# A change to a kernel

A Trainium2 kernel in raw Bass. Each change is traced through the code before it is run; then its result is given, and at the end why.

## The inputs

From the reference program:

~~~python
kernel_name = 'mk_gnn_ffn_d2_gnn_r16_ad7b88'
~~~

The reference program's inputs, by name, type and shape:

~~~text
x: float32 [6250, 256]
src: int32 [100000]
dst: int32 [100000]
edge_weight: float32 [100000]
L0_gnn_W: float32 [256, 256]
L0_gnn_bias: float32 [256]
L0_gnn_gamma: float32 [256]
L0_gnn_beta: float32 [256]
L0_ffn_attention_mask: float32 [8, 1, 1, 256]
L0_ffn_wr: float32 [256, 1]
L0_ffn_br: float32 [1]
L0_ffn_w1: float32 [256, 1024]
L0_ffn_b1: float32 [1024]
L0_ffn_w2: float32 [1024, 256]
L0_ffn_b2: float32 [256]
L1_gnn_W1: float32 [256, 256]
L1_gnn_b1: float32 [256]
L1_gnn_W2: float32 [256, 256]
L1_gnn_b2: float32 [256]
L1_gnn_eps: float32 [1]
L1_gnn_offset: float32 [256]
L1_gnn_scale: float32 [256]
L1_ffn_Wr: float32 [256, 8]
L1_ffn_br: float32 [8]
L1_ffn_ln_g: float32 [8, 256]
L1_ffn_ln_b: float32 [8, 256]
L1_ffn_W1: float32 [8, 256, 1024]
L1_ffn_b1: float32 [8, 1024]
L1_ffn_W2: float32 [8, 1024, 256]
L1_ffn_b2: float32 [8, 256]
~~~

## The kernel

This version passes the check below. Parts that the changes do not touch are left out, as marked.

~~~python
from contextlib import ExitStack, contextmanager
import concourse.bass as bass
from concourse import mybir
ALU = mybir.AluOpType
ACT = mybir.ActivationFunctionType
AX = mybir.AxisListType
F32 = mybir.dt.float32
I32 = mybir.dt.int32
U32 = mybir.dt.uint32
F32R = mybir.dt.float32r
BF16 = mybir.dt.bfloat16
P = 128
D = 256
KD = D // P
N = 6250
NT = -(-N // P)
NLAST = N - (NT - 1) * P
E = 100000
EP = 125
EJ = E // EP
GC = 20
NG = EJ // GC
EG = 5
BLK = 6 * GC
NBLK = -(-EJ // BLK)
RUN = 8
TP, TB = 50, 25
# ... lines 28 to 33 left out
GB = 16
GSEM = 4
STEPS = CHUNKS // GB
BANK = 512
GROUP = 7
GROUPS = NT // GROUP
TOPK = max(1, int(0.5 * N)) - 1
NE = 8
HM = 1024
MT = 2 * P
UNITS = -(-NT // 2)
MTILES = (2 * NT * P + NE * (MT - 1)) // MT
SC = MTILES * MT // P
MIN_PAIRS = 2 * NT * P // (2 * MT)
PEELED = 4
# ... lines 49 to 53 left out
        self.engine, self.sem, self.base, self.n = engine, sem, 0, 0
# ... lines 55 to 66 left out
def wait(engine, sem, value):
    if not (isinstance(value, int) and value <= 0):
        engine.wait_ge(sem, value)
def build(nc, x, src, dst, edge_weight, g0_w, g0_bias, g0_gamma, g0_beta, f0_wr, f0_br, f0_w1, f0_b1, f0_w2, f0_b2,
          g1_w1, g1_b1, g1_w2, g1_b2, g1_eps, g1_offset, g1_scale, m_wr, m_br, m_g, m_b, m_w1, m_b1, m_w2, m_b2, out):
    dram = lambda name, shape, dt=F32: nc.dram_tensor(name, shape, dt, kind="Internal").ap()
    table = [dram("table0", (NT * P, D)), dram("table1", (NT * P, D))]
    records = dram("records", (2 * RECORDS,))
# ... lines 75 to 81 stand in the diff
    with ctx:
        def sem(name):
            return ctx.enter_context(nc.semaphore(name))
        def sb(name, shape, dt=F32, at=None):
            return (at or ctx).enter_context(nc.sbuf_tensor(name, shape, dt))
        s = Steps(nc.vector, sem("vector_step"))
        dma_open = sem("indirect_dma_open")
        psum = ctx.enter_context(nc.psum_tensor("psum", [P, 8, BANK], F32))
        X = sb("X", [P, NT + 1, D])
        ident = sb("ident", [P, P])
        columns = sb("columns", [P, P])
        before = sb("before", [P, P])
        ones = sb("ones", [P, P])
        ones_last = sb("ones_last", [P, P])
        part = sb("part", [P, 1])
        chunk_tile = sb("chunk_tile", [1, 7 * P], I32)
        stats = sb("stats", [P, NT, 6])
        moments = sb("moments", [P, NT, 2])
        rstd = sb("rstd", [P, NT])
# ... lines 101 to 109 stand in the diff
            pe.matmul(to, a_hi, b_hi, start=first, stop=False)
            pe.matmul(to, a_hi, b_lo, start=False, stop=False)
            return pe.matmul(to, a_lo, b_hi, start=False, stop=last)
        def row(of, t):
            return of[:, bass.ds(t, 1), :].rearrange("p a d -> p (a d)")
        def group_rows(of, g):
            return of[:, bass.ts(g, GROUP), :]
# ... lines 117 to 152 left out
        with ExitStack() as scope, nc.Block() as block:
# ... lines 154 to 156 left out
            fields = here("fields", [P, 2, EJ])
# ... lines 158 to 168 left out
            total = here("total", [P, TP])
# ... lines 170 to 195 left out
            zero = to_row[:].rearrange("p u j q -> p (u j q)")
# ... lines 197 to 199 left out
            x_loaded = sem("x_loaded")
# ... lines 201 to 207 stand in the diff
            COLUMNS_KEPT, GROUPS_KEPT, RUNS_KNOWN = 1, 2, 3
            hi_kept, lo_kept, bases_moved = sem("base_hi_kept"), sem("base_lo_kept"), sem("bases_moved")
            map_ready, map_moved = sem("map_ready"), sem("map_moved")
            spread_ready, edges_spread, placed = sem("spread_ready"), sem("edges_spread"), sem("placed")
# ... lines 212 to 216 left out
            stored = [sem(f"xn_stored{u}") for u in range(4)]
            ROW_PIECES, STATS_PER, XN_FROM, XN_PER = 4, 7, 9, 2
# ... lines 219 to 230 left out
            def _(sp):
# ... lines 232 to 235 left out
                sp.dma_start(X[:, 0:NT - 1, :], by_node(x)).then_inc(x_loaded, 16)
# ... lines 237 to 245 stand in the diff
                sp.dma_start(hot[EP + 1:EP + 2, :, :], base_lo[0:TP, :]).then_inc(bases_moved, 16)
# ... lines 247 to 251 left out
                for t in range(NT):
                    sp.wait_ge(xn_ready, t + 1)
                    sp.dma_start(table[0][t * P:(t + 1) * P, :], xn[:, t % 4, :]).then_inc(stored[t % 4], 16)
                for u in range(2):
                    sp.wait_ge(scattered[u], 16 * RUNS_D * (NG // 2))
# ... lines 257 to 263 stand in the diff
                pool.iota(small_i[:, 0:P], [[1, P]], base=0, channel_multiplier=0).then_inc(iota_done, 1)
# ... lines 265 to 269 left out
                pool.wait_ge(records_clear, 16)
                def scatter(g):
                    if g % EG == 0:
                        pool.wait_ge(placed, g // EG + 1)
# ... lines 274 to 276 left out
                    pool.sem_inc(dma_open, 1)
# ... lines 278 to 284 left out
            def _(dve):
                dve.memset(X[:, NT - 1:NT + 1, :], 0.0).then_inc(pads_set, 1)
# ... lines 287 to 317 left out
                for t in range(NT):
                    dve.tensor_scalar(hot[0:EP, t, :], tile_b[0:EP, :], float(t), None, ALU.is_equal).then_inc(hot_done, 1)
# ... lines 320 to 335 left out
                dve.tensor_copy(total[0:NG, :], psum[0:NG, 2, 0:TP]).then_inc(counts_kept, 1)
# ... lines 337 to 342 left out
                dve.tensor_scalar(run_slot[0:NG, 0:NT], first_run[0:NG, :], float(RUN), None, ALU.mult).then_inc(counts_kept, 1)
# ... lines 344 to 352 left out
                for bank, n in ((4, 4 * BLK), (5, EJ - 4 * BLK)):
                    at = slice((bank - 4) * 4 * BLK, (bank - 4) * 4 * BLK + n)
                    dve.tensor_tensor(base_lo[0:TP, at], psum[0:TP, bank, 0:n], base_hi[0:TP, at], ALU.subtract).then_inc(lo_kept, 1)
# ... lines 356 to 365 left out
                def place_runs(k):
                    n = chunk_groups(k)
                    dve.wait_ge(edges_spread, k + 1)
                    of = psum[:, 7, 0:n * 2 * (NT + 1)].rearrange("p (g e) -> p g e", g=n)
# ... lines 370 to 375 left out
                    dve.scalar_tensor_tensor(place[:, EG * k:EG * k + n, :], run_no[:].unsqueeze(1).to_broadcast([P, n, RUNS_D]), float(RUN),
                                             moved[:, 0:n, :], ALU.mult, ALU.add).then_inc(placed, 1)
                spread_edges(0)
                s(dve.tensor_tensor(passed, chunk_no[:].unsqueeze(2).to_broadcast([P, 7, NT]),
                                    upto[:].unsqueeze(1).to_broadcast([P, 7, NT]), ALU.is_ge))
                s(dve.tensor_reduce(chunk_tile_f[:], passed, AX.X, ALU.add))
# ... lines 382 to 388 stand in the diff
                    dve.tensor_reduce(slot_i[0:EP, u, :], psum[0:EP, 2 * u:2 * u + 2, 0:GC * TB].rearrange("p b (j t) -> p j b t", t=TB),
                                      AX.XY, ALU.max).then_inc(slots_read, 1)
                for g in range(NG):
# ... lines 392 to 407 left out
                    for q in range(ROW_PIECES):
                        of = slice(q * GC // ROW_PIECES, (q + 1) * GC // ROW_PIECES)
                        shape = [EP, GC // ROW_PIECES, P]
                        dve.tensor_tensor(to_row[0:EP, u, of, :], row_i[0:EP, u, of].unsqueeze(2).to_broadcast(shape),
                                          columns[0:EP, :].unsqueeze(1).to_broadcast(shape), ALU.is_equal).then_inc(to_row_ready, 1)
# ... lines 413 to 424 left out
            def _(act):
# ... lines 426 to 428 left out
                for g in range(NG):
# ... lines 430 to 440 left out
                    for t in tiles_in(g):
                        if t >= 4:
                            act.wait_ge(stored[t % 4], 16 * (t // 4))
                        act.activation(xn[:, t % 4, :], row(X, t), ACT.Identity, bias=minus_mean[:, t:t + 1],
                                       scale=rstd[:, t:t + 1]).then_inc(xn_ready, 1)
            @block.tensor
            def _(pe):
# ... lines 448 to 461 left out
                pe.matmul(psum[0:NG, 2, 64:64 + TP], before[0:NG, 0:NG], total[0:NG, :], start=True, stop=True).then_inc(counts_made, 1)
                pe.matmul(psum[:, 3, 0:TP], ones[0:NG, :], total[0:NG, :], start=True, stop=True).then_inc(counts_made, 1)
# ... lines 464 to 511 left out
        A = AT[:].rearrange("p k n -> p (k n)").rearrange("p (t d) -> p t d", d=D)
        node_stats = sb("node_stats", [P, KD, NT + 1, 6], at=graph)
        complete = sb("complete", [1, STEPS], at=graph)
        finished = sb("finished", [1, STEPS + 1], at=graph)
# ... lines 516 to 520 left out
        with ExitStack() as scope, nc.Block() as block:
# ... lines 522 to 530 left out
            def _(sp):
                by_chunk = records[0:2 * TRASH].rearrange("(c w) -> c w", w=2 * P)
                for b in range(7):
                    sp.dma_start(rows[0:rows_of(b), b, :], by_chunk[b * P:b * P + rows_of(b), :]).then_inc(rows_in[b // 4], 16)
                sp.wait_ge(ends_made, 4)
                sp.wait_ge(weights_made, 2)
                for of, to in zip((source, local, weight), kept_fields):
                    sp.dma_start(to, of[:]).then_inc(fields_out, 16)
                sp.wait_ge(fields_out, 48)
            @block.tensor
            def _(pe):
                for b in range(7):
                    if b % 4 == 0:
                        pe.wait_ge(rows_in[b // 4], 64 if b == 0 else 48)
                    for f in range(2):
                        ins = pe.transpose(psum[:, 2 * f + b // 4, b % 4 * P:b % 4 * P + rows_of(b)],
                                           rows[0:rows_of(b), b, :].rearrange("p (q f) -> p f q", f=2)[:, f, :],
                                           ident[0:rows_of(b), 0:rows_of(b)])
                    if b in (3, 6):
                        ins.then_inc(turned, 1)
            @block.vector
            def _(dve):
                for h, (lo, hi) in enumerate(HALVES):
                    dve.wait_ge(turned, h + 1)
                    if h:
                        dve.wait_ge(ends_made, 2)
                    n = hi - lo
                    s(dve.tensor_copy(code_i[:, 0:n], psum[:, h, 0:n]))
                    dve.tensor_scalar(source[:, lo:hi], code_i[:, 0:n], 7, None, ALU.logical_shift_right).then_inc(ends_made, 1)
                    s(dve.tensor_scalar(local_i[:, 0:n], code_i[:, 0:n], P - 1, None, ALU.bitwise_and))
                    dve.tensor_copy(local[:, lo:hi], local_i[:, 0:n]).then_inc(ends_made, 1)
            @block.scalar
            def _(act):
                for h, (lo, hi) in enumerate(HALVES):
                    act.wait_ge(turned, h + 1)
                    act.copy(weight[:, lo:hi], psum[:, 2 + h, 0:hi - lo]).then_inc(weights_made, 1)
# ... lines 567 to 715 left out
                added = sem(name + "added")
# ... lines 717 to 731 left out
                def _(sp):
                    tiles_of.load(sp)
                @block.gpsimd
                def _(pool):
                    for n in range(STEPS):
                        u = n % 2
                        for g in range(GROUPS_OF):
                            if n >= 2:
                                pool.wait_ge(pairs_summed, ((n - 2) * GB + (g + 1) * GSEM) // 2)
                            pool.sem_inc(dma_open, 1)
                            for j in range(g * GSEM, (g + 1) * GSEM):
                                pool.indirect_dma_start(
                                    got[:, u, j, :], None, rows,
                                    bass.IndirectOffsetOnAxis(ap=source[:, n * GB + j:n * GB + j + 1].bitcast(U32), axis=0)
                                ).then_inc(gathered[u][g], 16)
# ... lines 747 to 874 left out
                self.ring = sb(name + "ring", [P, groups, GROUP, D], at=scope)
# ... lines 876 to 918 left out
        with ExitStack() as scope, nc.Block() as block:
# ... lines 920 to 931 left out
            def _(sp):
                for to, of in ((gamma, g0_gamma), (beta, g0_beta), (bias, g0_bias)):
                    sp.dma_start(to[:], of).then_inc(params, 16)
                sp.dma_start(wr[:], f0_wr.partition_broadcast(P)).then_inc(params, 16)
                sp.dma_start(f0_br_row[:], f0_br.partition_broadcast(P)).then_inc(params, 16)
                token.load(sp)
                sp.wait_ge(params, 80)
            @block.scalar
            def _(act):
                act.wait_ge(var_ready, 2)
                act.activation(root[:], root[:], ACT.Sqrt).then_inc(root_ready, 1)
                token.split_high(act)
                row_root(act, 3)
                def turn_out(g, u, again):
                    for m in range(GROUP):
                        act.wait_ge(turn.turned, g * GROUP + (m + 1))
                        act.copy(AT[:, :, bass.ds((g * GROUP + m) * P, P)], psum[:, m, 0:D].rearrange("p (k n) -> p k n", k=KD)
                                 ).then_inc(turn.out, 1)
                over_groups(act, turn_out)
            @block.gpsimd
            def _(pool):
                token.split_low(pool)
                def residual(g, u, again):
                    pool.wait_ge(turn.ready, g + 1)
                    pool.tensor_tensor(group_rows(X, g), group_rows(X, g), turn.ring[:, u, :, :], ALU.add).then_inc(ring_used, 1)
                over_groups(pool, residual)
            @block.tensor
            def _(pe):
                pe.wait_ge(diagonal_ready, 1)
                for v in range(2):
                    for k in range(KD):
                        ins = pe.matmul(psum[:, 7, v * D + k * P:v * D + (k + 1) * P], ones[:], diagonal[:, v, k, :],
                                        start=True, stop=True)
                ins.then_inc(coef_rows, 1)
                pe.wait_ge(params, 80)
                over_groups(pe, lambda g, u, again: [turn.turn(pe, g, u, m, u or again) for m in range(GROUP)])
            @block.vector
            def _(dve):
# ... lines 970 to 987 left out
                for g in range(GROUPS):
                    h, own = A[:, g * GROUP:(g + 1) * GROUP, :], X[:, g * GROUP:(g + 1) * GROUP, :]
# ... lines 990 to 1010 left out
        class TopK:
            STEPS = 36
# ... lines 1013 to 1082 left out
        with ExitStack() as scope, nc.Block() as block:
# ... lines 1084 to 1091 left out
            made, made_out = sem("f0_made"), sem("f0_made_out")
            QUARTER = HB * MT // 4
# ... lines 1094 to 1096 left out
            def rounds(engine, start, work):
                def at(n, u):
                    def part(d):
                        if isinstance(n, int) and not 0 <= n + d < UNITS:
                            return None
                        return n + d, (u + d) % 2
# ... lines 1103 to 1116 left out
            def _(pe):
                def work(n, searching, part):
# ... lines 1119 to 1144 left out
            def _(act):
                def work(n, searching, part):
# ... lines 1147 to 1150 left out
                    if part(1):
                        m, u = part(1)
                        wait(act, made, 2 * (m - 1))
                        for q in range(4):
# ... lines 1155 to 1159 left out
                            of = slice(q * QUARTER, (q + 1) * QUARTER)
# ... lines 1161 to 1171 left out
            def _(pool):
                def work(n, searching, part):
                    if part(2):
                        m, u = part(2)
                        pool.wait_ge(x_hi_ready, m + 1)
                        pool.tensor_tensor(xt_lo[:, u, :, :], AT[:, :, bass.ts(m, MT)], xt_hi[:, u, :, :],
                                           ALU.subtract).then_inc(x_ready, 1)
                    if part(1):
                        m, u = part(1)
                        for q in range(4):
                            of = slice(q * QUARTER, (q + 1) * QUARTER)
                            pool.wait_ge(h_hi, 4 * m + (q + 1))
                            pool.tensor_tensor(ht_lo[:, u, of], ht[:, of], ht_hi[:, u, of], ALU.subtract).then_inc(h_split, 1)
                rounds(pool, -2, work)
            @block.vector
            def _(dve):
                topk.search(dve, s)
                with s.loop(0, GROUPS, 2) as g:
                    for m in range(GROUP):
                        t = g * GROUP + m
                        own = row(X, t).rearrange("p (k n) -> p k n", k=KD)
                        dve.wait_ge(made_out, t + 1)
                        ins = dve.scalar_tensor_tensor(own, AT[:, :, bass.ts(t, P)], mw[:, bass.ds(t, 1)], own, ALU.mult, ALU.add)
                    s(ins)
                    for m in range(GROUP):
                        ins = dve.bn_stats(row(stats, g * GROUP + m), row(X, g * GROUP + m))
                    s(ins)
                row_moments(dve, s)
# ... lines 1200 to 1202 left out
        with ExitStack() as scope, nc.Block() as block:
# ... lines 1204 to 1206 left out
            stored = sem("t1_stored")
# ... lines 1208 to 1210 left out
            def _(sp):
                sp.dma_start(eps1[:], g1_eps.partition_broadcast(P)).then_inc(eps_in, 16)
                for to, of in zip((source, local, weight), kept_fields):
                    sp.dma_start(to[:], of).then_inc(fields_in, 16)
                def store(g, u, again):
                    sp.wait_ge(turn.ready, g + 1)
                    sp.dma_start(table_rows[:, bass.ts(g, GROUP), :], turn.ring[:, u, :, :]).then_inc(stored, 16)
                each_group(store)
                sp.wait_ge(stored, 16 * GROUPS)
                sp.wait_ge(eps_in, 16)
                sp.wait_ge(fields_in, 48)
            @block.scalar
            def _(act):
                row_root(act, 4)
                act.wait_ge(eps_ready, 1)
                def keep_own(g, u, again):
                    act.wait_ge(turn.ready, g + 1)
                    act.activation(A[:, g * GROUP:(g + 1) * GROUP, :], turn.ring[:, u, :, :], ACT.Copy, scale=eps1[:, 0:1])
                each_group(keep_own)
            @block.vector
            def _(dve):
                dve.wait_ge(eps_in, 16)
                dve.tensor_scalar(eps1[:], eps1[:], 1.0, None, ALU.add).then_inc(eps_ready, 1)
                row_rstd(dve, s, 1e-5, 4)
                each_group(lambda g, u, again: turn.normalise(dve, g, u))
# ... lines 1236 to 1238 left out
        with ExitStack() as scope, nc.Block() as block:
            here = lambda what, shape, dt=F32: sb("r_" + what, shape, dt, scope)
            C = 2 * NT
# ... lines 1242 to 1244 left out
            logit, work, work2 = here("logit", [P, NT, NE]), here("work", [P, NT, NE]), here("work2", [P, NT, NE])
# ... lines 1246 to 1248 left out
            expo, total = here("expo", [P, NT, NE]), here("total", [P, NT])
            prob = here("prob", [P, NT, 2])
            sums = here("sums", [P, NE, C + 1])
            keep = here("keep", [P, NE, C + 1])
            upto = here("upto", [P, NE, C + 1])
# ... lines 1254 to 1266 stand in the diff
            kept = sem("r_kept")
# ... lines 1268 to 1274 stand in the diff
                sp.dma_start(br[:], m_br.partition_broadcast(P)).then_inc(params, 16)
                table_rows = expert_table.rearrange("(t p) d -> p t d", p=P)
                def keep_rows(g, u, again):
# ... lines 1278 to 1284 stand in the diff
                             allow_slow_non_contiguous=True).then_inc(map_out, 16)
                sp.wait_ge(map_out, 16)
                sp.dma_start(expert[:], expert_row.rearrange("(a p) -> a p", a=1)).then_inc(map_in, 16)
                sp.wait_ge(map_in, 16)
            @block.scalar
            def _(act):
# ... lines 1291 to 1301 left out
                act.activation(expo[:].rearrange("p t e -> p (t e)"), work[:].rearrange("p t e -> p (t e)"),
# ... lines 1303 to 1308 stand in the diff
                def score(g, m):
# ... lines 1310 to 1321 left out
                flat = hot[:].rearrange("p t k e -> p (t k e)")
                for h in range(2):
                    part_of = flat[:, h * NT * NE:(h + 1) * NT * NE]
# ... lines 1325 to 1337 stand in the diff
                row_rstd(dve, s, 1e-5, 5)
# ... lines 1339 to 1342 left out
                s(dve.reciprocal(pick[:], root2[:]))
                s(dve.tensor_tensor(rstd[:], rstd[:], pick[:], ALU.mult))
                each_group(lambda g, u, again: turn.normalise(dve, g, u))
                s(dve.memset(keep[:], 1.0))
                s(dve.memset(keep[:, :, 0:1], 0.0))
# ... lines 1348 to 1353 stand in the diff
                wide = lambda a: a.unsqueeze(2).to_broadcast([P, NT, NE])
                s(dve.tensor_tensor(logit[:], psum[:, 7, 0:NT * NE].rearrange("p (t e) -> p t e", e=NE), wide(root2[:]), ALU.mult))
                s(dve.tensor_tensor(logit[:], logit[:], br[:].unsqueeze(1).to_broadcast([P, NT, NE]), ALU.add))
                def best(k, scores):
                    s(dve.tensor_reduce(top[:, :, k], scores[:], AX.X, ALU.max))
# ... lines 1359 to 1362 left out
                    s(dve.tensor_tensor(hot[:, :, k, :], numbers, wide(pick[:]), ALU.is_equal))
                best(0, logit)
                s(dve.scalar_tensor_tensor(work[:], hot[:, :, 0, :], -1e30, logit[:], ALU.mult, ALU.add))
                best(1, work)
                dve.engine_nop().then_inc(hot_ready, 1)
# ... lines 1368 to 1373 stand in the diff
                                      psum[:, 5 + h, 0:NT * NE].rearrange("p (c e) -> p e c", e=NE)))
                s(dve.tensor_tensor_scan(upto[:].rearrange("p e c -> p (e c)"), keep[:].rearrange("p e c -> p (e c)"),
                                         sums[:].rearrange("p e c -> p (e c)"), 0.0, ALU.mult, ALU.add))
                s(dve.tensor_scalar(ntile_i[:], upto[:, :, C], float(MT - 1), None, ALU.add))
# ... lines 1378 to 1391 left out
                s(dve.tensor_scalar(slot_part[:], slot[:], 7, None, ALU.logical_shift_right))
                s(dve.tensor_copy(slot_hi[:], slot_part[:]))
                def hots(g, u, again):
                    if again:
# ... lines 1396 to 1403 stand in the diff
                                      ALU.is_equal).then_inc(hots_ready, 1)
                over_groups(dve, hots)
                s(dve.tensor_scalar(past[:], tiles_upto[:], part[:, 0:1], None, ALU.is_le))
                s(dve.tensor_reduce(exp_f[:], past[:], AX.X, ALU.add))
                dve.tensor_scalar(exp_i[:], exp_f[:], float(NE - 1), None, ALU.min).then_inc(map_ready, 1)
# ... lines 1409 to 1423 stand in the diff
                loaded = here(what, shape)
# ... lines 1425 to 1427 left out
            w1, w1_lo = loaded_and_low("w1", [P, 2, KD * HM])
# ... lines 1429 to 1435 stand in the diff
            ht = here("ht", [P, HB * MT])
            ht_hi, ht_lo = here("ht_hi", [P, 2, HB * MT], F32R), here("ht_lo", [P, 2, HB * MT], F32R)
# ... lines 1438 to 1443 left out
            w2_hi_ready, w2_ready = sem("e_w2_hi"), sem("e_w2_ready")
# ... lines 1445 to 1451 stand in the diff
                    def part(d):
                        if isinstance(n, int) and n + d < 0 or d >= left:
                            return None
                        return n + d, (u + d) % 2
                    return part
                pairs = engine.value_load(tile_pairs[0:1, 0:1], min_val=MIN_PAIRS - PEELED, max_val=MTILES // 2 - PEELED)
# ... lines 1458 to 1467 left out
            def uses(m, u, count):
                return (m - u) * (count // 2)
            @block.sync
            def _(sp):
                def work(part):
                    if part(3):
                        m, u = part(3)
                        one = expert_of(sp, m)
                        wait(sp, hid, HB * (m - 1))
                        sp.dma_start(w1[:, u, :], m_w1[one, :, :, :].rearrange("a p k n -> p (a k n)")).then_inc(w1_in[u], 16)
                    if part(2):
                        m, u = part(2)
                        one = expert_of(sp, m)
                        wait(sp, made, 2 * (m - 1))
                        sp.dma_start(w2[:, u, :], m_w2[one, :, :, :].rearrange("a p k n -> p (a k n)")).then_inc(w2_in[u], 16)
                sp.dma_start(gain[:], m_g.rearrange("e p k -> p e k")).then_inc(params, 16)
# ... lines 1484 to 1493 stand in the diff
                        wait(pool, rows_in[u], uses(m, u, 32))
                        pool.tensor_copy(nodes[:, u, :], node_of[:, bass.ds(2 * m, 2)]).then_inc(nodes_ready, 1)
                        pool.wait_ge(nodes_ready, m + 1)
                        pool.sem_inc(dma_open, 1)
                        for j in range(2):
# ... lines 1499 to 1505 stand in the diff
                    if part(1):
# ... lines 1507 to 1509 left out
                        for b in range(HB):
                            wait(pe, hid_out, m * HB + (b - 3))
# ... lines 1512 to 1517 left out
                    if part(2):
                        m, u = part(2)
                        pe.wait_ge(rows_in[u], uses(m, u, 32) + 32)
                        wait(pe, x_ready, m - 1)
# ... lines 1522 to 1526 left out
                    if part(0):
# ... lines 1528 to 1530 left out
                        for j in range(2):
                            wait(pe, made_out, 2 * m + (j - 1))
# ... lines 1533 to 1540 left out
            def _(dve):
                def work(part):
                    def low_of_w2(q):
                        m, u = part(0)
                        of = slice(q * QUARTER, (q + 1) * QUARTER)
                        if q == 0:
                            dve.wait_ge(w2_hi_ready, m + 1)
                        dve.tensor_tensor(w2_lo[:, u, of], w2[:, u, of], w2_hi[:, u, of], ALU.subtract).then_inc(w2_ready, 1)
                    def low_of_inner(q):
                        m, u = part(1)
                        of = slice(q * QUARTER, (q + 1) * QUARTER)
                        dve.wait_ge(h_hi, 4 * m + (q + 1))
                        dve.tensor_tensor(ht_lo[:, u, of], ht[:, of], ht_hi[:, u, of], ALU.subtract).then_inc(h_split, 1)
# ... lines 1554 to 1560 left out
                    if part(2):
# ... lines 1562 to 1564 left out
                        wait(dve, hid, HB * (m - 1))
                        wait(dve, x_ready, m)
# ... lines 1567 to 1576 left out
                        dve.wait_ge(w1_hi_ready, m + 1)
                        dve.tensor_tensor(w1_lo[:, u, :], w1[:, u, :], w1_hi[:, u, :], ALU.subtract).then_inc(w1_ready, 1)
# ... lines 1579 to 1585 stand in the diff
                dve.wait_ge(params, 64)
# ... lines 1587 to 1592 stand in the diff
                        one = expert_of(act, m)
                        wait(act, made, 2 * (m - 1))
                        for q in range(4):
                            wait(act, h_split, 4 * (m - 1) + (q + 1))
                            for b in range(q * HB // 4, (q + 1) * HB // 4):
                                act.wait_ge(hid, m * HB + (b + 1))
                                act.activation(ht[:, b * MT:(b + 1) * MT], psum[:, 1 + b % 4, 0:MT], ACT.Gelu,
                                               bias=b1[:, one, b]).then_inc(hid_out, 1)
                            of = slice(q * QUARTER, (q + 1) * QUARTER)
                            act.wait_ge(hid_out, m * HB + (q + 1) * (HB // 4))
# ... lines 1603 to 1611 stand in the diff
                        wait(act, hid, HB * (m - 1))
                        act.copy(w1_hi[:, u, :], w1[:, u, :]).then_inc(w1_hi_ready, 1)
                    if part(1):
                        m, u = part(1)
                        act.wait_ge(w2_in[u], uses(m, u, 16) + 16)
                        wait(act, made, 2 * (m - 1))
# ... lines 1618 to 1663 stand in the diff
           L1_ffn_b2):
# ... lines 1665 to 1690 left out
~~~

## The check

Each version is built for the chip and then run in the instruction-level simulator with its race detector on. The run must end, and the outputs must be finite and agree with the reference within bounds. A version can fail by a data race, a semaphore race, a deadlock, NaN or inf, wrong values, a read of memory that it has not written, or a refusal by the build. The simulator fills memory that was never written with NaN and refuses most reads of bytes that still belong to an earlier tile.

## Change 1, to the kernel above

~~~diff
--- before.py
+++ after.py
@@ -75,7 +75,7 @@
     kept_fields = [dram("edge_source", (P, CHUNKS), I32), dram("edge_local", (P, CHUNKS)), dram("edge_weights", (P, CHUNKS))]
     chunk_tile_row = dram("chunk_tile_row", (7 * P,), I32)
     expert_table = dram("expert_table", (NT * P, D))
-    slots_out = dram("slots_out", (MTILES * MT, D))
+    combined = dram("combined", ((NT + 1) * P, D))
     expert_row = dram("expert_row", (P,), I32)
     by_node = lambda a: a[0:(NT - 1) * P, :].rearrange("(t p) d -> p t d", p=P)
     ctx = ExitStack()
@@ -101,9 +101,9 @@
         mw = sb("mw", [P, NT])
         expert = sb("expert", [1, P], I32)
         tile_pairs = sb("tile_pairs", [P, 1], I32)
-        slot = sb("slot", [P, 2 * NT], I32)
-        share = sb("share", [P, NT, 2])
         node_of = sb("node_of", [P, SC], I32)
+        home_of = sb("home_of", [P, SC], I32)
+        share_of = sb("share_of", [P, SC])
         wgt = sb("wgt", [P, NT])
         f0_br_row = sb("f0_br_row", [P, 1])
         def split_product(pe, to, a_hi, a_lo, b_hi, b_lo, first, last):
@@ -201,7 +201,7 @@
             pads_set = sem("pads_set")
             iota_done = sem("iota_done")
             zero_set = sem("zero_set")
-            records_clear, slots_clear = sem("records_clear"), sem("slots_clear")
+            records_clear = sem("records_clear")
             consts_done, hot_done = sem("consts_done"), sem("hot_done")
             counts_made, counts_kept = sem("counts_made"), sem("counts_kept")
             COLUMN_TOTALS, SAME_GROUP, GROUP_TOTALS, SUMS_OVER_GROUPS, BASES = 1, 2, 3, 5, 6
@@ -237,9 +237,6 @@
                 sp.dma_start(X[0:NLAST, NT - 1, :], x[(NT - 1) * P:N, :]).then_inc(x_loaded, 16)
                 sp.wait_ge(zero_set, 1)
                 sp.dma_start(records.rearrange("(q c) -> q c", q=P), zero[:, 0:words]).then_inc(records_clear, 16)
-                left = slots_out[2 * MIN_PAIRS * MT:MTILES * MT, :].rearrange("(h q r) d -> h q (r d)", h=2, q=P)
-                for h in range(2):
-                    sp.dma_start(left[h], zero[:, 0:(MTILES - 2 * MIN_PAIRS) * MT // (2 * P) * D]).then_inc(slots_clear, 16)
                 sp.wait_ge(hi_kept, 2)
                 sp.dma_start(hot[EP:EP + 1, :, :], base_hi[0:TP, :]).then_inc(bases_moved, 16)
                 sp.wait_ge(lo_kept, 2)
@@ -257,7 +254,6 @@
                 for u in range(4):
                     sp.wait_ge(stored[u], 16 * (NT // 4 + (u < NT % 4)))
                 sp.wait_ge(map_moved, 32)
-                sp.wait_ge(slots_clear, 32)
             @block.gpsimd
             def _(pool):
                 pool.memset(zero, 0.0).then_inc(zero_set, 1)
@@ -382,7 +378,6 @@
                 dve.tensor_scalar(chunk_tile_i[:], chunk_tile_f[:], float(NT - 1), None, ALU.min).then_inc(map_ready, 1)
                 place_runs(0)
                 dve.wait_ge(records_clear, 16)
-                dve.wait_ge(slots_clear, 32)
                 def read_slots(g):
                     u = g % 2
                     dve.wait_ge(ranked, g + 1)
@@ -1254,13 +1249,16 @@
             ntile_i, ntile = here("ntile_i", [P, NE], I32), here("ntile", [P, NE])
             tiles_upto, first = here("tiles_upto", [P, NE]), here("first", [P, NE])
             at = here("at", [P, C, NE])
+            slot, share = here("slot", [P, C], I32), here("share", [P, C])
             slot_f = here("slot_f", [P, C])
             past, exp_f, exp_i = here("past", [P, NE]), here("exp_f", [P, 1]), here("exp_i", [P, 1], I32)
             slot_part, slot_lo, slot_hi = here("slot_part", [P, C], I32), here("slot_lo", [P, C]), here("slot_hi", [P, C])
-            zero_row = here("zero_row", [1, P])
+            zero_row = here("zero_row", [1, 2 * SC])
             node = here("node", [P, NT])
             is_lo = here("is_lo", [P, 2, 2 * GROUP, P])
             is_hi = here("is_hi", [P, 2, 2 * GROUP, SC])
+            fields = here("fields", [P, 2, 2 * GROUP, 2, SC])
+            pad, past_end = here("pad", [P, SC]), here("past_end", [P, 1])
             turn = Turn("r_", scope, GROUPS)
             params = sem("r_params")
             scored = sem("r_scored")
@@ -1268,7 +1266,7 @@
             exp_ask, exp_done = sem("r_exp_ask"), sem("r_exp_done")
             hot_ready, ranked = sem("r_hot"), sem("r_ranked")
             map_ready, map_out, map_in = sem("r_map_ready"), sem("r_map_out"), sem("r_map_in")
-            hots_ready, placed = sem("r_hots_ready"), sem("r_placed")
+            hots_ready, fields_ready, placed = sem("r_hots_ready"), sem("r_fields_ready"), sem("r_placed")
             @block.sync
             def _(sp):
                 sp.dma_start(wr[:], m_wr.rearrange("(k p) n -> p k n", p=P)).then_inc(params, 16)
@@ -1278,7 +1276,8 @@
                     sp.wait_ge(turn.ready, g + 1)
                     sp.dma_start(table_rows[:, bass.ts(g, GROUP), :], turn.ring[:, u, :, :]).then_inc(kept, 16)
                 each_group(keep_rows)
-                sp.wait_ge(kept, 16 * GROUPS)
+                sp.dma_start(combined.rearrange("(t p) d -> p t d", p=P), X[:]).then_inc(kept, 16)
+                sp.wait_ge(kept, 16 * GROUPS + 16)
                 sp.wait_ge(params, 32)
                 sp.wait_ge(map_ready, 1)
                 sp.dma_start(expert_row.rearrange("(p a) -> p a", a=1), exp_i[:],
@@ -1303,6 +1302,17 @@
                                ACT.Exp).then_inc(exp_done, 1)
                 act.activation(prob[:].rearrange("p t e -> p (t e)"), top[:].rearrange("p t e -> p (t e)"),
                                ACT.Exp).then_inc(exp_done, 1)
+                def fill_fields(g, u, again):
+                    act.wait_ge(hots_ready, 2 * g + 2)
+                    if g >= 2:
+                        act.wait_ge(placed, g - 1)
+                    for c in range(2 * GROUP):
+                        t, k = g * GROUP + c // 2, c % 2
+                        act.activation(fields[:, u, c, 0, :], is_hi[:, u, c, :], ACT.Copy, scale=node[:, t:t + 1])
+                        ins = act.activation(fields[:, u, c, 1, :], is_hi[:, u, c, :], ACT.Copy, scale=share[:, 2 * t + k:2 * t + k + 1])
+                    ins.then_inc(fields_ready, 1)
+                for g in range(GROUPS):
+                    fill_fields(g, g % 2, g >= 2)
             @block.tensor
             def _(pe):
                 pe.wait_ge(params, 32)
@@ -1325,13 +1335,14 @@
                     pe.matmul(psum[:, 3 + h, 0:NT * NE], before[:], part_of, start=True, stop=True).then_inc(ranked, 1)
                     pe.matmul(psum[:, 5 + h, 0:NT * NE], ones[:], part_of, start=True, stop=True).then_inc(ranked, 1)
                 def place(g, u, again):
-                    pe.wait_ge(hots_ready, 2 * g + 2)
+                    pe.wait_ge(fields_ready, g + 1)
                     for c in range(2 * GROUP):
-                        ins = pe.matmul(psum[:, 0, 0:SC], is_lo[:, u, c, :], is_hi[:, u, c, :], start=False, stop=False)
+                        ins = pe.matmul(psum[:, 0, 0:2 * SC], is_lo[:, u, c, :], fields[:, u, c, :, :].rearrange("p f h -> p (f h)"),
+                                        start=False, stop=False)
                     ins.then_inc(placed, 1)
-                pe.matmul(psum[:, 0, 0:SC], zero_row[:], zero_row[:, 0:SC], start=True, stop=False)
+                pe.matmul(psum[:, 0, 0:2 * SC], zero_row[:, 0:P], zero_row[:], start=True, stop=False)
                 over_groups(pe, place)
-                pe.matmul(psum[:, 0, 0:SC], zero_row[:], zero_row[:, 0:SC], start=False, stop=True).then_inc(placed, 1)
+                pe.matmul(psum[:, 0, 0:2 * SC], zero_row[:, 0:P], zero_row[:], start=False, stop=True).then_inc(placed, 1)
             @block.vector
             def _(dve):
                 row_stats(dve, s, X)
@@ -1348,6 +1359,8 @@
                 s(dve.memset(sums[:, :, 0:1], 0.0))
                 s(dve.memset(zero_row[:], 0.0))
                 s(dve.tensor_scalar(node[:], columns[:, 0:NT], float(P), part[:, 0:1], ALU.mult, ALU.add))
+                s(dve.tensor_scalar(node[:], node[:], 1.0, None, ALU.add))
+                s(dve.tensor_scalar(past_end[:], part[:], float(NT * P + 1), None, ALU.add))
                 dve.wait_ge(params, 32)
                 dve.wait_ge(scored, NT)
                 numbers = columns[:, 0:NE].unsqueeze(1).to_broadcast([P, NT, NE])
@@ -1368,6 +1381,13 @@
                 s(dve.tensor_tensor(work[:], logit[:], wide(top[:, :, 0]), ALU.subtract))
                 s(dve.tensor_copy(pick[:], top[:, :, 0]))
                 dve.tensor_tensor(top[:], top[:], pick[:].unsqueeze(2).to_broadcast([P, NT, 2]), ALU.subtract).then_inc(exp_ask, 1)
+                dve.wait_ge(exp_done, 2)
+                s(dve.tensor_reduce(total[:], expo[:], AX.X, ALU.add))
+                s(dve.reciprocal(total[:], total[:]))
+                s(dve.tensor_tensor(prob[:], prob[:], total[:].unsqueeze(2).to_broadcast([P, NT, 2]), ALU.mult))
+                s(dve.tensor_reduce(total[:], prob[:], AX.X, ALU.add))
+                s(dve.reciprocal(total[:], total[:]))
+                s(dve.tensor_tensor(share[:].rearrange("p (t k) -> p t k", k=2), prob[:], total[:].unsqueeze(2).to_broadcast([P, NT, 2]), ALU.mult))
                 dve.wait_ge(ranked, 4)
                 for h in range(2):
                     s(dve.tensor_copy(sums[:, :, 1 + h * NT:1 + (h + 1) * NT],
@@ -1396,8 +1416,7 @@
                         dve.wait_ge(placed, g - 1)
                     for c in range(2 * GROUP):
                         at_c = bass.ds(g * (2 * GROUP) + c, 1)
-                        ins = dve.tensor_scalar(is_lo[:, u, c, :], columns[:], slot_lo[:, at_c], node[:, bass.ds(g * GROUP + c // 2, 1)],
-                                                ALU.is_equal, ALU.mult)
+                        ins = dve.tensor_scalar(is_lo[:, u, c, :], columns[:], slot_lo[:, at_c], None, ALU.is_equal)
                     ins.then_inc(hots_ready, 1)
                     dve.tensor_tensor(is_hi[:, u, :, :], columns[:, 0:SC].unsqueeze(1).to_broadcast([P, 2 * GROUP, SC]),
                                       slot_hi[:, bass.ts(g, 2 * GROUP)].unsqueeze(2).to_broadcast([P, 2 * GROUP, SC]),
@@ -1409,15 +1428,11 @@
                 s(dve.tensor_scalar(tile_pairs[:], tiles_upto[:, NE - 1:NE], 1.0, None, ALU.add))
                 s(dve.tensor_scalar(tile_pairs[:], tile_pairs[:], 1, None, ALU.logical_shift_right))
                 s(dve.tensor_scalar(tile_pairs[:], tile_pairs[:], float(-PEELED), None, ALU.add))
-                dve.wait_ge(exp_done, 2)
-                s(dve.tensor_reduce(total[:], expo[:], AX.X, ALU.add))
-                s(dve.reciprocal(total[:], total[:]))
-                s(dve.tensor_tensor(prob[:], prob[:], total[:].unsqueeze(2).to_broadcast([P, NT, 2]), ALU.mult))
-                s(dve.tensor_reduce(total[:], prob[:], AX.X, ALU.add))
-                s(dve.reciprocal(total[:], total[:]))
-                s(dve.tensor_tensor(share[:], prob[:], total[:].unsqueeze(2).to_broadcast([P, NT, 2]), ALU.mult))
                 dve.wait_ge(placed, GROUPS + 1)
-                s(dve.tensor_copy(node_of[:], psum[:, 0, 0:SC]))
+                s(dve.tensor_scalar(node_of[:], psum[:, 0, 0:SC], -1.0, 0.0, ALU.add, ALU.max))
+                s(dve.tensor_scalar(pad[:], psum[:, 0, 0:SC], 0.0, past_end[:, 0:1], ALU.is_equal, ALU.mult))
+                s(dve.scalar_tensor_tensor(home_of[:], pad[:], -1.0, psum[:, 0, 0:SC], ALU.add, ALU.add))
+                s(dve.tensor_copy(share_of[:], psum[:, 0, SC:2 * SC]))
         with ExitStack() as scope, nc.Block() as block:
             here = lambda what, shape, dt=F32: sb("e_" + what, shape, dt, scope)
             def loaded_and_low(what, shape):
@@ -1429,7 +1444,7 @@
             w2, w2_lo = loaded_and_low("w2", [P, 2, HB * D])
             gain, shift = here("gain", [P, NE, KD]), here("shift", [P, NE, KD])
             b1, b2 = here("b1", [P, NE, HB]), here("b2", [P, NE, D])
-            nodes = here("nodes", [P, 2, 2], I32)
+            nodes, homes = here("nodes", [P, 2, 2], I32), here("homes", [P, 2, 2], I32)
             rows = here("rows", [P, 2, 2, D])
             xt = here("xt", [P, KD * MT])
             xt_hi, xt_lo = here("xt_hi", [P, 2, KD * MT], F32R), here("xt_lo", [P, 2, KD * MT], F32R)
@@ -1445,7 +1460,9 @@
             turned, x_ready = sem("e_turned"), sem("e_x_ready")
             hid, hid_out, h_hi, h_split = sem("e_hid"), sem("e_hid_out"), sem("e_h_hi"), sem("e_h_split")
             made, made_out = sem("e_made"), sem("e_made_out")
-            stored = [sem("e_stored0"), sem("e_stored1")]
+            scaled, homes_ready = sem("e_scaled"), sem("e_homes_ready")
+            added = [sem("e_added0"), sem("e_added1")]
+            finished = sem("e_finished")
             QUARTER = HB * MT // 4
             def rounds(engine, start, work, loop=None):
                 def at(n, u, left):
@@ -1484,10 +1501,27 @@
                 sp.dma_start(shift[:], m_b.rearrange("e p k -> p e k")).then_inc(params, 16)
                 sp.dma_start(b1[:], m_b1.rearrange("e p k -> p e k")).then_inc(params, 16)
                 sp.dma_start(b2[:].rearrange("p e n -> p (e n)"), m_b2.rearrange("e n -> (e n)").partition_broadcast(P)).then_inc(params, 16)
-                rounds(sp, -3, work)
+                pairs = rounds(sp, -3, work)
+                for u in range(2):
+                    sp.wait_ge(added[u], 32 * pairs + 32 * PEELED)
+                    sp.sem_inc(dma_open, 1)
+                flat = lambda of: of.rearrange("n d -> (n d)").rearrange("(p f) -> p f", p=P)
+                sp.dma_start(flat(out), flat(combined[0:N, :])).then_inc(finished, 16)
+                sp.wait_ge(finished, 16)
             @block.gpsimd
             def _(pool):
+                def add_rows(m, u):
+                    pool.wait_ge(scaled, 2 * m + 2)
+                    wait(pool, added[1 - u], uses(m - 1, 1 - u, 32) + 32 if not (isinstance(m, int) and m == 0) else 0)
+                    pool.tensor_copy(homes[:, u, :], home_of[:, bass.ds(2 * m, 2)]).then_inc(homes_ready, 1)
+                    pool.wait_ge(homes_ready, m + 1)
+                    pool.sem_inc(dma_open, 1)
+                    for j in range(2):
+                        pool.indirect_dma_start(combined, bass.IndirectOffsetOnAxis(ap=homes[:, u, j:j + 1].bitcast(U32), axis=0),
+                                                y[:, u, j, :], None, compute_op=ALU.add).then_inc(added[u], 16)
                 def work(part):
+                    if part(-1):
+                        add_rows(*part(-1))
                     if part(3):
                         m, u = part(3)
                         wait(pool, turned, m - 1)
@@ -1499,7 +1533,8 @@
                             pool.indirect_dma_start(
                                 rows[:, u, j, :], None, expert_table,
                                 bass.IndirectOffsetOnAxis(ap=nodes[:, u, j:j + 1].bitcast(U32), axis=0)).then_inc(rows_in[u], 16)
-                rounds(pool, -3, work)
+                pairs = rounds(pool, -3, work)
+                add_rows(2 * pairs + (2 * PEELED - 1), 1)
             @block.tensor
             def _(pe):
                 def work(part):
@@ -1579,7 +1614,7 @@
                     if part(0):
                         m, u = part(0)
                         bias = b2[:, expert_of(dve, m), :].rearrange("p a n -> p (a n)")
-                        wait(dve, stored[u], uses(m, u, 16))
+                        wait(dve, added[u], uses(m, u, 32))
                         for j in range(2):
                             dve.wait_ge(made, 2 * m + (j + 1))
                             dve.tensor_tensor(y[:, u, j, :], psum[:, 5 + j, 0:D], bias, ALU.add).then_inc(made_out, 1)
@@ -1587,6 +1622,10 @@
                 rounds(dve, -2, work, lambda first, last: s.loop(first, last, 4))
             @block.scalar
             def _(act):
+                def scale_rows(m, u):
+                    for j in range(2):
+                        act.wait_ge(made_out, 2 * m + (j + 1))
+                        act.activation(y[:, u, j, :], y[:, u, j, :], ACT.Copy, scale=share_of[:, bass.ds(2 * m + j, 1)]).then_inc(scaled, 1)
                 def work(part):
                     if part(1):
                         m, u = part(1)
@@ -1603,9 +1642,7 @@
                             act.copy(ht_hi[:, u, of], ht[:, of]).then_inc(h_hi, 1)
                     if part(-1):
                         m, u = part(-1)
-                        act.wait_ge(made_out, 2 * (m + 1))
-                        act.dma_start(slots_out[bass.ts(m, MT), :].rearrange("(s p) d -> p s d", p=P),
-                                      y[:, u, :, :]).then_inc(stored[u], 16)
+                        scale_rows(m, u)
                     if part(2):
                         m, u = part(2)
                         act.wait_ge(w1_in[u], uses(m, u, 16) + 16)
@@ -1618,46 +1655,7 @@
                         act.copy(w2_hi[:, u, :], w2[:, u, :]).then_inc(w2_hi_ready, 1)
                 act.wait_ge(params, 64)
                 pairs = rounds(act, -2, work)
-                act.wait_ge(made_out, 4 * pairs + 4 * PEELED)
-                act.dma_start(slots_out[bass.ts(2 * pairs + (2 * PEELED - 1), MT), :].rearrange("(s p) d -> p s d", p=P),
-                              y[:, 1, :, :]).then_inc(stored[1], 16)
-                for u in range(2):
-                    act.wait_ge(stored[u], 16 * pairs + 16 * PEELED)
-                    act.sem_inc(dma_open, 1)
-        RING = 2 * GROUP
-        with ExitStack() as scope, nc.Block() as block:
-            got = sb("c_got", [P, RING, D], at=scope)
-            fetched = [sem(f"c_fetched{m}") for m in range(GROUP)]
-            added = sem("c_added")
-            stored = sem("c_stored")
-            @block.gpsimd
-            def _(pool):
-                for c in range(2 * NT):
-                    if c >= RING:
-                        pool.wait_ge(added, c - RING + 1)
-                    pool.indirect_dma_start(got[:, c % RING, :], None, slots_out,
-                                            bass.IndirectOffsetOnAxis(ap=slot[:, c:c + 1].bitcast(U32), axis=0)
-                                            ).then_inc(fetched[c % RING // 2], 16)
-            @block.vector
-            def _(dve):
-                with dve.Fori(0, NT // GROUP) as g:
-                    for r in range(RING):
-                        own = X[:, bass.ds(g * GROUP + r // 2, 1), :].rearrange("p a d -> p (a d)")
-                        if r % 2 == 0:
-                            dve.wait_ge(fetched[r // 2], (g + 1) * 32)
-                        else:
-                            dve.wait_ge(added, g * RING + r)
-                        dve.scalar_tensor_tensor(own, got[:, r, :], share[:, bass.ds(g * GROUP + r // 2, 1), r % 2], own,
-                                                 ALU.mult, ALU.add).then_inc(added, 1)
-            @block.sync
-            def _(sp):
-                with sp.Fori(0, GROUPS - 1) as g:
-                    sp.wait_ge(added, (g + 1) * RING)
-                    sp.dma_start(by_node(out)[:, bass.ts(g, GROUP), :], group_rows(X, g)).then_inc(stored, 16)
-                sp.wait_ge(added, 2 * NT)
-                sp.dma_start(by_node(out)[:, NT - GROUP:NT - 1, :], X[:, NT - GROUP:NT - 1, :]).then_inc(stored, 16)
-                sp.dma_start(out[(NT - 1) * P:N, :], X[0:NLAST, NT - 1, :]).then_inc(stored, 16)
-                sp.wait_ge(stored, 16 * (GROUPS + 1))
+                scale_rows(2 * pairs + (2 * PEELED - 1), 1)
 def kernel(x, src, dst, edge_weight, L0_gnn_W, L0_gnn_bias, L0_gnn_gamma, L0_gnn_beta, L0_ffn_attention_mask, L0_ffn_wr,
            L0_ffn_br, L0_ffn_w1, L0_ffn_b1, L0_ffn_w2, L0_ffn_b2, L1_gnn_W1, L1_gnn_b1, L1_gnn_W2, L1_gnn_b2, L1_gnn_eps,
            L1_gnn_offset, L1_gnn_scale, L1_ffn_Wr, L1_ffn_br, L1_ffn_ln_g, L1_ffn_ln_b, L1_ffn_W1, L1_ffn_b1, L1_ffn_W2,
~~~

### Trace

1. The hunks, in the diff's order:
   - `slots_out` becomes DRAM `combined`, (NT+1)·P = 6400 rows.
   - `slot` and `share` move into the router scope. `home_of` and `share_of` (112 columns each) join `node_of`.
   - `slots_clear`, its two stores and its two waits go.
   - The router gains `fields`, `pad`, `past_end`, a wider `zero_row` and `fields_ready`.
   - X is copied to `combined` on `kept`.
   - ScalarE fills `fields`, and the placing matmul reads it into bank 0, 224 columns.
   - VectorE makes `node` 1-based, computes shares earlier and decodes bank 0.
   - The expert block gets `homes`, `scaled`, `homes_ready`, `added[2]` and `finished`.
   - GpSimd accumulates y into `combined`, ScalarE scales y, SP copies to `out`, and the combine block goes.

2. Constants: NT = 49, GROUPS = 7, MT = 256, MTILES = 14584//256 = 56, SC = 112, MIN_PAIRS = 24. The matmul output is 224 fp32 = 896 bytes of a 2 KiB bank.

3. Removed `slots_clear`: does `to_row`, which `zero` views, lose a guard? `dve.wait_ge(records_clear, 16)` remains and covers the only store still reading `zero`. It closes.

4. Space. `fields` is 2·14·2·112·4 = 25088 bytes, and the other router growth is about 2 KiB. X takes 51200, the ring 50176, `is_lo` 14336 and `is_hi` 12544. Small [P,49,8], [P,8,99] and [P,98,8] tiles add about 22 KB, constants about 6 KB. With `xr` and the rest the sum is near 198 KB, under about 208 KiB.
   Is AT, some 50 KB, still live? That would push it over. Its scope end is not printed. The expert block holds X, w1/w2 with hi halves, ht, ht_hi, ht_lo and b2, about 166 KB even if the low halves share storage, so AT cannot be live there. A release before the router fits, but the printed lines do not settle it.

5. X copy. `combined.rearrange("(t p) d -> p t d", p=P)` has 50 tiles, matching X [P,50,256]. Column 49 was zeroed by `dve.memset(X[:, NT - 1:NT + 1, :], 0.0)`. No printed router line writes X. `sp.wait_ge(kept, 16 * GROUPS + 16)` is 128 for eight DMAs, a full count, before the block ends.

6. Earlier share computation: can VectorE wait for exponentials that ScalarE delays? `exp_ask` is incremented just before `dve.wait_ge(exp_done, 2)`, and both Exp activations precede `fill_fields` on ScalarE. Some ScalarE lines before them are left out. `share` is finished through `s(...)` before any `hots_ready`.

7. Placing loop.
   - g=0: VectorE brings `hots_ready` to 2; ScalarE waits 2, fills u=0, `fields_ready` = 1; TensorE waits 1, `placed` = 1.
   - g=2: VectorE and ScalarE both wait `placed` ≥ 1 before rewriting u=0. `placed` = 1 implies TensorE saw `fields_ready` = 1, so ScalarE's reads of `is_hi` are also finished.
   - g=6: `hots_ready` 14, `placed` ≥ 5, `fields_ready` 7; the closing matmul makes `placed` 8 = GROUPS+1.

   TensorE's read of `is_lo` is ordered through ScalarE's wait. No cycle appears.

8. Accumulation. The first matmul, `start=True`, covers all 224 columns, 128 partitions; the rest add. `zero_row[:, 0:P]` and `zero_row[:]` have K=1, M=128, N=224, with memset earlier. This agrees with the Trainium skill's PSUM page, on which the first matmul clears the bits and later ones add.

9. Decode. A filled slot holds node+1, so `node_of` = node and `home_of` = 0−1+node+1 = node. An empty slot gives `node_of` 0, `pad` = p+6273, `home_of` = p+6272, at most 6399. Each VectorE instruction takes one PSUM input. Share column 2t+k matches slot index 14g+c. Empty slots get share 0.

10. y hand-off. Tile m: VectorE writes y[u] after `added[u]` ≥ (m−u)·16: m=0 → 0, m=2 → 32, m=51 → 800, exactly the earlier tiles of that parity. ScalarE scales each j after `made_out` 2m+j+1, and GpSimd waits `scaled` 2m+2. In-place scaling is ordered on both sides.

11. Accumulating DMAs across tiles. m=1: wait `added[0]` ≥ 32; m=2: `added[1]` ≥ 32; m=51: `added[0]` ≥ (50−0)·16+32 = 832, the 26 even tiles through 50. So tile m starts only after m−1 has landed. `homes[u]`, last read by m−2, is free for the same reason; `homes_ready` m+1 guards the index copy. Two writes of one node come from two experts, hence different tiles.

12. Within a tile, can j=0 and j=1 name the same row? Real nodes are unique per expert. Empty slots at one partition in both columns name the same row 6272+p, and no wait stands between the two DMAs. The Trainium skill's DMA page says an accumulate beside another access of the same bytes can lose a write. Here both addends are y·0 = 0, and rows past 6250 are not read: `combined[0:N, :]`. Values are safe. Whether the detector reports two indirect accumulates on one queue is the open risk; the scatter lines that would show its treatment of in-flight indirect writes are left out.

13. Liveness. GpSimd round n waits for ScalarE to scale n−1 before gathering n+3. ScalarE's round n needs VectorE's tile n−1, which needs `added` for n−3, issued in GpSimd round n−2. Transposes of n+2 need the gather of round n−1. Every dependency points to an earlier round or an earlier place in the round. Last trip: rounds end with tile T−2 added, then `add_rows(2 * pairs + (2 * PEELED - 1), 1)` and the matching `scale_rows` handle T−1.

14. Finish. Each parity has pairs+4 tiles of 32, so SP's `32 * pairs + 32 * PEELED` is the full count. The output copy is 128 × 12500 fp32, and SP waits `finished`. Accumulation is issued from GpSimd, which the Trainium skill's DMA page requires; source and destination are fp32.

15. Forecast: values, counts and shapes agree throughout. The riskiest new access is the accumulate into `combined`; across tiles it is closed by the wait on `added[1 - u]`. The residual doubts are the pad rows shared by two columns, with data race as the next likeliest result, and the unseen end of AT. A pass is likelier.

Verdict before the run: it passes the check (chance of passing: 64 in 100).

### Result

The version failed with a data race.

~~~text
RaceCondition: Single-core race (core 0)
READ(combined) without proper synchronization with prior op WRITE(combined) that updates e_added1 to 400, but this READ only waited on e_added1 >= 384. Both are SDMA packets (numbered per (queue, engine) ring, over the whole run, in the order their producers registered them): prior is packet #1892 on SWDGE queue 0 (qPoolDynamic) engine 8; current is packet #1893 on SWDGE queue 0 (qPoolDynamic) engine 8: same ring (engine 8), but no packet from #1892 up to (not including) #1893 carries DMB, and a bit on the later packet itself orders nothing before it. Remedy: DMB on the earlier packet (or one  [cut]
Prior Instruction I-43327 :  PL DMACopy out=[dt.float32@combined_set:[[256, 6400], [1, 256]]] in=[dt.float32@e_y_set+512:[[1024, 128], [1, 256]], dt.uint32@e_homes_set+2:[[4, 128], [1, 1]], R[Pool_last_index_43325]] queue=qPoolDynamic mode=Copy oob_is_err=True cce_op=AluOpType.add single_packet=False ant_dge_precooked=False  update:S[e_added1]+=16
Current Instruction I-43330 :  PL DMACopy out=[dt.float32@combined_set:[[256, 6400], [1, 256]]] in=[dt.float32@e_y_set+768:[[1024, 128], [1, 256]], dt.uint32@e_homes_set+3:[[4, 128], [1, 1]], R[Pool_last_index_43328]] queue=qPoolDynamic mode=Copy oob_is_err=True cce_op=AluOpType.add single_packet=False ant_dge_precooked=False  update:S[e_added1]+=16
~~~

## Trying a fix

Step 12 found it. `e_added1` 384 covers tiles 1 to 23; tile 25's `j=0` raises it to 400 and `j=1` rereads shared rows of `combined` on ring 8. Packets #1892 and #1893 need the completion between them, so `j=1` must wait for `j=0`'s 16.

~~~diff
--- before.py
+++ after.py
@@ -1516,6 +1516,8 @@
                     pool.tensor_copy(homes[:, u, :], home_of[:, bass.ds(2 * m, 2)]).then_inc(homes_ready, 1)
                     pool.wait_ge(homes_ready, m + 1)
-                    pool.sem_inc(dma_open, 1)
                     for j in range(2):
+                        if j:
+                            pool.wait_ge(added[u], uses(m, u, 32) + 16)
+                        pool.sem_inc(dma_open, 1)
                         pool.indirect_dma_start(combined, bass.IndirectOffsetOnAxis(ap=homes[:, u, j:j + 1].bitcast(U32), axis=0),
                                                 y[:, u, j, :], None, compute_op=ALU.add).then_inc(added[u], 16)
~~~

For `m=25`, `j=1` waits for 24·16+16 = 400, which needs all of `j=0` and every earlier odd tile, so its read follows the write. GpSimd has already issued `j=0`, so the wait can end. Per-tile totals stay 32 and no space is added. The extra `dma_open` increment follows the existing pattern. Remaining risks are one more computed wait in the loop, a count at which another engine waits on `dma_open`, and faults hidden later in the run. Chance of passing: 85 in 100.

The patched version passed the check.

The patched version, not run on a chip, passed, which bears out that the missing wait between the two columns was the fault and that no other stood behind it. It does not show which tiles share pad rows. The patch also makes one more `dma_open` increment per tile; no printed line waits on that semaphore, and the message does not name it. The patch cures the race and keeps the change whole. It gives up the overlap of a tile's two accumulates in every tile, also where their rows are distinct.

## Why change 1 failed

The deciding rule is in the Trainium skill's DMA page: nothing holds the bytes between an accumulate's read and its later write, so the earlier DMA's semaphore must be waited for. Before the change each tile was stored by a plain DMA to its own rows of `slots_out`, and VectorE added the rows, ordered by `added`. Only the checker objects; on a chip (not run) the outputs should not change: the addends are y times share 0, and `combined[0:N, :]` never reads these rows.

The trace in hindsight. Step 12 found the exact pair: "Empty slots at one partition in both columns name the same row 6272+p, and no wait stands between the two DMAs." It then said "Values are safe" and left the detector's view as "the open risk", though the check lists a data race apart from wrong values. Step 15 followed with "A pass is likelier". What was left unchecked is whether two accumulates on one queue count as ordered. Within one ring a read after an earlier packet's write is not ordered, and the page cited in step 12 says a write can be lost "from the same ring". An earlier line of `add_rows` waits between tiles, but nothing did so between the two `indirect_dma_start` calls of one tile.

The forecast needed one more question: does some tile hold fewer than 128 real rows? With experts padded to 256-slot tiles that is very likely, though the drawn counts are not printed. Step 11's finding across tiles holds (m=51: 832), and the patched version leaves its waits as they were. The space doubt in step 4 did not come about, since the build went through.

To carry over. When padding slots are sent to dump rows by an accumulating DMA, check that no two DMAs in flight without a semaphore wait share a dump row. Zero addends and unread rows make the values safe but leave the race.
